# Layer norms, cross-attention, residual and top-1 routed gated expert feed-forward

A Trainium2 kernel in raw Bass, and a series of changes to it. Each change is traced through the code, then its result is given.

The kernel takes 2048 tokens as four chunks of four 128-row tiles, and the tensor, scalar, vector and GPSIMD engines walk the same `SCHEDULE` of 24 steps per chunk. Over these steps the tensor engine issues scores for the next chunk, transposed scores and value products for the current one, and output projection, transposes and router matmuls for tiles of the chunk before. For tiles below 12 these last stages share the PSUM tensors `work_ps[0]` and `work_ps[1]`, which the scalar and vector engines read back; the last four tiles use separate PSUM pairs. After routing, one-hot matmuls assign tokens to 23 slot tiles, which are gathered from DRAM, passed through their expert in four quarters and scattered to the output. Explicit semaphores, each counting completed stages, order every hand-over between engines.

## The inputs

The reference program's inputs, by name, type and shape:

~~~text
x: float32 [2, 1024, 256]
ctx_1024: float32 [2, 154, 256]
condB_tau: float32 [2]
fside_BxS2_0: float32 [2, 154]
L0_xcond_Wq: float32 [256, 256]
L0_xcond_bq: float32 [256]
L0_xcond_Wk: float32 [256, 256]
L0_xcond_bk: float32 [256]
L0_xcond_Wv: float32 [256, 256]
L0_xcond_bv: float32 [256]
L0_xcond_Wo: float32 [256, 256]
L0_xcond_bo: float32 [256]
L0_ffn_router_w: float32 [256, 8]
L0_ffn_router_b: float32 [8]
L0_ffn_w1: float32 [8, 256, 2048]
L0_ffn_b1: float32 [8, 2048]
L0_ffn_w2: float32 [8, 1024, 256]
L0_ffn_b2: float32 [8, 256]
~~~

## The kernel

This version passes the check below. Parts that the changes do not touch are left out, as marked.

~~~python
from contextlib import ExitStack
import numpy as np
import concourse.bass as bass
from concourse import mybir
ALU = mybir.AluOpType
ACT = mybir.ActivationFunctionType
AX_X = mybir.AxisListType.X
F32 = mybir.dt.float32
BF16 = mybir.dt.bfloat16
I32 = mybir.dt.int32
U32 = mybir.dt.uint32
P = 128
BATCH, SEQ, DIM = 2, 1024, 256
HEADS, HDIM = 16, 16
CTX = 154
CTX_PAD = 160
HEAD_ROWS = 128
REST = CTX - HEAD_ROWS
EXPERTS, HIDDEN = 8, 1024
EPS = 1e-5
SCALE = HDIM ** -0.5
TOKENS = BATCH * SEQ
TILES = TOKENS // P
CHUNK = 512
CHUNKS = TOKENS // CHUNK
TPC = CHUNK // P
KD = DIM // P
GROUPS = HEADS // 4
SLOT_TILES = TOKENS // P + EXPERTS - 1
QUARTERS = 4
HQ = HIDDEN // QUARTERS
KH = HQ // P
HIDDEN_BLOCKS = 2 * KH
BANK = 512
Q_PARTS = (0, 0, 1, 1, 0, 2)
K_PARTS = (0, 1, 0, 1, 2, 0)
SPLIT = len(Q_PARTS) * HDIM
STACK = SPLIT + 3
STACK_T = STACK + 3
HEADS_PER_BANK = BANK // CTX
SCORE_BANKS = -(-HEADS // HEADS_PER_BANK)
UNITS_PER_GROUP = 5
UNITS = GROUPS * UNITS_PER_GROUP
EXPERT_W = KD * 2 * HQ + KH * DIM
EARLY_EXPERTS = 2
MAX_AT = 1
UNIT_AT = 5
OUT_PERIOD = 4
TURN_O, NORMALISE, TURN_ON, COPY_ON, PROJECT, RESIDUAL, NORM2, TURN_X2, COPY_X2, ROUTE, LOGITS = 2, 3, 4, 5, 5, 6, 8, 10, 11, 12, 13
Q_AT = {2: (0, 3), 3: (0, 14)}
PROBS = 6
WARM_UPS = 20
GATHERS = 4
RING = 3
def constants():
    p = np.arange(P)
    parts = {
        "ident": np.eye(P),
        "upper": (p[:, None] < p[None, :]) * 1.0,
        "slot_in_tile": np.tile(p, (P, 1)),
        "first_expert": np.tile(EXPERTS - np.arange(EXPERTS), (P, 1)),
        "tile_starts": np.tile(np.arange(TILES) * P, (P, 1)),
        "slot_tile": np.tile(np.arange(SLOT_TILES), (P, 1)),
        "tile_of_token": np.tile(np.arange(TILES), (P, 1)),
        "row": p[:, None],
        "one8": np.ones((P, EXPERTS)),
        "spare_row": TOKENS + np.stack([np.tile(p[:, None], (1, SLOT_TILES)),
                                        P * np.arange(SLOT_TILES)[None, :] + p[:, None]], axis=1).reshape(P, -1),
        "carry": np.tile((np.arange(EXPERTS * TILES) % TILES > 0) * 1.0, (P, 1)),
        "rest_rows": ((p[:, None] // 32 == np.arange(4)[None, :]) & (p[:, None] % 32 < REST)) * 1.0,
    }
    at, spans = 0, {}
    for name, a in parts.items():
        spans[name] = (at, at + a.shape[1])
        at += a.shape[1]
    return np.concatenate([np.asarray(a, np.float32) for a in parts.values()], axis=1), spans
CONSTANTS, SPANS = constants()
def build(nc, x, ctx_t, tau, delta, wq, bq, wk, bk, wv, bv, wo, bo, rw, rb, weights, b1, b2, const, ones, minus_ones, out,
# ... lines 79 to 81 left out
    with ctx:
        def sb(name, shape, dt=F32, stack=ctx):
            return stack.enter_context(nc.sbuf_tensor(name, shape, dt))
        def bank(name):
            return ctx.enter_context(nc.psum_tensor(name, [P, BANK], F32))
        def sem(name):
            return ctx.enter_context(nc.semaphore(name))
        consts = sb("consts", [P, CONSTANTS.shape[1]])
        slot_row = sb("slot_row", [P, 2, SLOT_TILES], U32)
        tile_expert = sb("tile_expert", [1, SLOT_TILES], I32)
        def const_of(name):
            return consts[:, SPANS[name][0]:SPANS[name][1]]
        ident = const_of("ident")
# ... lines 95 to 118 left out
        row_buf = sb("row_buf", [P, TPC, 2 * DIM], stack=early)
        x2n_t = sb("x2n_t", [P, TPC, KD, P], stack=early)
        bo_sb = sb("bo_sb", [P, DIM], stack=early)
        wo_sb = sb("wo_sb", [P, KD, DIM], stack=early)
        rw_sb = sb("rw_sb", [P, KD, EXPERTS], stack=early)
        rb_sb = sb("rb_sb", [P, EXPERTS], stack=early)
        bq_sb = sb("bq_sb", [P, KD], stack=early)
        bk_sb = sb("bk_sb", [P, KD], stack=early)
# ... lines 127 to 131 left out
        rstd1 = sb("rstd1", [P, TILES], stack=early)
        stats2 = sb("stats2", [P, TILES, 6], stack=early)
        mv2 = sb("mv2", [P, TILES, 2], stack=early)
        var2 = sb("var2", [P, TILES], stack=early)
        rstd2 = sb("rstd2", [P, TILES], stack=early)
        warm = sb("warm", [P, CHUNK], BF16, early)
        minus_half = sb("minus_half", [P, TPC], stack=early)
        logits = sb("logits", [P, TILES, EXPERTS], stack=early)
        upper_b = sb("upper_b", [P, P], BF16, early)
        lanes_b = sb("lanes_b", [P, P], BF16, early)
        ones_b = sb("ones_b", [P, P], BF16, early)
        setup = early.enter_context(ExitStack())
        v_tmp = sb("v_tmp", [P, BATCH, 2, DIM], stack=setup)
        ctx_sb = sb("ctx_sb", [P, KD, BATCH, CTX_PAD], stack=setup)
        k_full = sb("k_full", [P, BATCH, KD, CTX_PAD], stack=setup)
        k_rest = sb("k_rest", [P, BATCH, KD, CTX_PAD], stack=setup)
        k_split = sb("k_split", [P, BATCH, KD, 3, CTX_PAD], BF16, setup)
        delta_sb = sb("delta_sb", [BATCH, CTX], stack=setup)
        delta_rest = sb("delta_rest", [BATCH, CTX], stack=setup)
# ... lines 151 to 269 left out
        def stack_slot(c):
            return (c + 2) % 3
        def out_ps(t):
            n = t % TPC if t >= TILES - TPC else 0
            return (work_ps, score_ps, st_ps, o_ps)[n]
        def slot_used(sem_of, engine, n, j):
            if j < RING:
                back = j + SLOT_TILES - max(i for i in range(SLOT_TILES) if i % RING == j)
            else:
                back = RING
            if not isinstance(n, int) or n >= back:
                engine.wait_ge(sem_of, n - back + 1)
        STEPS = SCORE_BANKS * TPC
        SCHEDULE = [(c, i) for c in range(-1, CHUNKS) for i in range(STEPS)] + [(CHUNKS, 0), (CHUNKS, 1)]
        def due(c, i, step):
            chunk, n = divmod(STEPS * (c - 1) + i - step, STEPS)
            return [TPC * chunk + n // OUT_PERIOD] if 0 <= chunk < CHUNKS - 1 and n in range(0, TPC * OUT_PERIOD, OUT_PERIOD) else []
        def unit_due(c, i, lag):
            chunk, unit = divmod(STEPS * c + i - UNIT_AT - lag, STEPS)
            return [(chunk, unit)] if 0 <= chunk < CHUNKS and unit < UNITS else []
        def q_due(c, i, step):
            return [chunk for chunk, at in Q_AT.items() if (c, i) == (at[0], at[1] + step)]
        @block.sync
        def _(sp):
# ... lines 294 to 303 left out
            sp.dma_start(wv_sb[:, :, :], wv.rearrange("(k p) n -> p k n", p=P)).then_inc(s_v_inputs, 16)
            sp.dma_start(bv_sb[:, :], bv.rearrange("(o n) -> o n", o=1).to_broadcast([P, DIM])).then_inc(s_v_inputs, 16)
            for c in range(1, CHUNKS):
                sp.dma_start(x_sb[:, TPC * c:TPC * (c + 1), :],
                             x[CHUNK * c:CHUNK * (c + 1), :].rearrange("(t p) d -> p t d", p=P)).then_inc(s_x[c], 16)
            sp.dma_start(wo_sb[:, :, :], wo.rearrange("(k p) n -> p k n", p=P)).then_inc(s_out_weights, 16)
            sp.dma_start(bo_sb[:, :], bo.rearrange("(o n) -> o n", o=1).to_broadcast([P, DIM])).then_inc(s_out_weights, 16)
            sp.dma_start(rw_sb[:, :, :], rw.rearrange("(k p) n -> p k n", p=P)).then_inc(s_out_weights, 16)
            sp.dma_start(rb_sb[:, :], rb.rearrange("(o n) -> o n", o=1).to_broadcast([P, EXPERTS])).then_inc(s_out_weights, 16)
            sp.dma_start(b1_sb[:, :, :], b1.rearrange("p (e m) -> p e m", m=HIDDEN_BLOCKS)).then_inc(s_biases, 16)
            for n in range(3):
# ... lines 315 to 319 left out
            def store_q(c):
                sp.wait_ge(q_low, c + 1)
                sp.dma_start(q_parts[c].rearrange("(m p) w s -> p m (w s)", p=P),
                             q_split[:, :, :, :].rearrange("p m w s -> p m (w s)")).then_inc(q_stored, 16)
            def load_q(c):
                sp.wait_ge(q_stored, 16 * (c + 1))
                if c >= 3:
                    sp.wait_ge(st_ready, UNITS * (c - 2))
                for n, part in enumerate(Q_PARTS):
                    src = q_parts[c][:, part, :].rearrange("(h d) s -> d h s", d=HDIM)
                    sp.dma_start(q_stack[HDIM * n:HDIM * (n + 1), stack_slot(c), :, :], src).then_inc(q_loaded[c], 16)
            def store_k(b):
                sp.wait_ge(k_split_done, b + 1)
                sp.dma_start(k_parts[b].rearrange("(m p) w s -> p m (w s)", p=P),
                             k_split[:, b, :, :, :].rearrange("p m w s -> p m (w s)")).then_inc(k_stored[b], 16)
            def load_k(b):
                src = d_parts[b].rearrange("w (o s) -> w o s", o=1).to_broadcast([3, HEADS, CTX])
                sp.dma_start(k_stack[SPLIT:STACK, b, :, 0:CTX], src).then_inc(k_loaded[b], 16)
                sp.wait_ge(k_stored[b], 16)
                for n, part in enumerate(K_PARTS):
                    src = k_parts[b][:, part, 0:CTX].rearrange("(h d) s -> d h s", d=HDIM)
                    sp.dma_start(k_stack[HDIM * n:HDIM * (n + 1), b, :, 0:CTX], src).then_inc(k_loaded[b], 16)
            def store_rows(t):
                sp.wait_ge(ln2_done, t + 1)
                sp.dma_start(rows[P * t:P * (t + 1), :], row_buf[:, t % TPC, :]).then_inc(rows_stored[t % TPC], 16)
            def load_experts(q, first, last):
                for e in range(first, last):
                    sp.dma_start(w_sb[:, (q % 2) * EXPERTS + e, :], weights[q, :, e, :]).then_inc(s_quarter[q], 16)
# ... lines 348 to 360 left out
            for c in range(-1, CHUNKS):
# ... lines 362 to 367 left out
                if c == CHUNKS - 1:
                    sp.wait_ge(st_ready, UNITS * c)
                    sp.wait_ge(max_loaded, 3 * 16 * CHUNKS)
                    load_experts(0, EARLY_EXPERTS, EXPERTS - 1)
                if c >= 1:
                    for t in range(TPC):
                        store_rows(TPC * (c - 1) + t)
            sp.wait_ge(st_ready, UNITS * CHUNKS)
            load_experts(0, EXPERTS - 1, EXPERTS)
            for t in range(TILES - TPC, TILES):
                store_rows(t)
            sp.wait_ge(pv_done, UNITS * CHUNKS)
            sp.dma_start(b2_sb[:, :, :].rearrange("p e n -> p (e n)"),
                         b2.rearrange("(o n) -> o n", o=1).to_broadcast([P, EXPERTS * DIM])).then_inc(s_biases, 16)
            for q in range(QUARTERS):
                if q == 1:
# ... lines 384 to 393 left out
        def _(pool):
# ... lines 395 to 399 left out
            def power(var, rstd, mv, t0, n, signal):
                pool.tensor_scalar(var[:, t0:t0 + n], mv[:, t0:t0 + n, 1], EPS, None, ALU.add).then_inc(pool_step, 1)
                count[0] += 1
                pool.wait_ge(pool_step, count[0])
                pool.tensor_tensor(rstd[:, t0:t0 + n], var[:, t0:t0 + n], minus_half[:, 0:n],
                                   ALU.pow).then_inc(signal, 1)
            count = [0]
            def power1(c):
                pool.wait_ge(ln1_stats, c + 1)
                if c == 0:
                    pool.wait_ge(pool_ready, 2)
                power(var1, rstd1, mv1, TPC * c, TPC, rstd1_done)
            def add_bo(c):
                pool.wait_ge(ln1_done, c + 1)
                if c == 0:
                    pool.wait_ge(s_out_weights, 64)
                at = x_sb[:, TPC * c:TPC * (c + 1), :]
                pool.tensor_tensor(at, at, bo_sb[:, :].rearrange("p (o n) -> p o n", o=1).to_broadcast([P, TPC, DIM]),
                                   ALU.add).then_inc(x_biased, 1)
            def power2(t):
                pool.wait_ge(ln2_stats, t + 1)
                power(var2, rstd2, mv2, t, 1, rstd2_done)
# ... lines 422 to 428 left out
            for b in range(BATCH):
                pool.wait_ge(v_copied, 2 * b + 1)
                pool.tensor_tensor(v_main[:, b, :, 0:HDIM], v_tmp[:, b, 0, :].rearrange("p (h d) -> p h d", d=HDIM),
                                   bv_sb[:, :].rearrange("p (h d) -> p h d", d=HDIM), ALU.add).then_inc(v_done, 1)
                pool.wait_ge(v_copied, 2 * b + 2)
                pool.tensor_tensor(v_tmp[:, b, 1, :], v_tmp[:, b, 1, :], bv_sb[:, :], ALU.add).then_inc(v_biased, 1)
                pool.wait_ge(v_biased, b + 1)
                pool.tensor_tensor(v_rest[:, b, :, :, 0:HDIM],
                                   v_tmp[:, b, 1, :].rearrange("p (g j d) -> p g j d", g=GROUPS, j=4), wide,
                                   ALU.mult).then_inc(v_done, 1)
                pool.tensor_copy(v_rest[:, b, :, :, HDIM],
                                 mask.rearrange("p (o j) -> p o j", o=1).to_broadcast([P, GROUPS, 4])).then_inc(v_done, 1)
            pool.memset(v_main[:, :, :, HDIM:HDIM + 1], 1.0).then_inc(v_done, 1)
            for c, i in SCHEDULE:
# ... lines 443 to 456 left out
            for n in range(TPC):
                pool.wait_ge(rows_stored[n], 16 * CHUNKS)
            def gather(j):
                if j >= GATHERS:
                    pool.wait_ge(xin_ready, j - GATHERS + 1)
                    pool.wait_ge(y_started, j - GATHERS + 1)
                pool.indirect_dma_start(slot_in[:, j % GATHERS, :], None, rows,
                                        bass.IndirectOffsetOnAxis(slot_row[:, 0, j:j + 1], 0)).then_inc(gathered[j % GATHERS], 16)
# ... lines 465 to 467 left out
            for j in range(SLOT_TILES):
                expert = pool.value_load(tile_expert[0:1, j:j + 1], min_val=0, max_val=EXPERTS - 1)
                pool.wait_ge(gathered[j % GATHERS], 16 * (j // GATHERS + 1))
                pool.tensor_tensor(y_acc[:, j, :], slot_in[:, j % GATHERS, DIM:2 * DIM],
                                   b2_sb[:, bass.ds(expert, 1), :].rearrange("p o n -> p (o n)"),
                                   ALU.add).then_inc(y_started, 1)
                if j + GATHERS < SLOT_TILES:
                    gather(j + GATHERS)
            for j in range(SLOT_TILES):
                pool.wait_ge(y_added, SLOT_TILES * (QUARTERS - 1) + j + 1)
                pool.indirect_dma_start(out, bass.IndirectOffsetOnAxis(slot_row[:, 1, j:j + 1], 0), y_acc[:, j, :],
                                        None).then_inc(s_out, 16)
            pool.wait_ge(s_out, 16 * SLOT_TILES)
        @block.tensor
        def _(pe):
# ... lines 483 to 486 left out
            def turn_x(c):
                pe.wait_ge(ln1_done, c + 1)
                if c >= 1:
                    pe.wait_ge(q_rest_done, KD * c)
                if c >= 2:
                    pe.wait_ge(mt_copied, 1)
                for k in range(KD):
                    for t in range(TPC):
                        ins = pe.transpose(work_ps[k][:, P * t:P * (t + 1)], xn[:, c % 2, t, P * k:P * (k + 1)], ident)
                    ins.then_inc(xt_ready, 1)
# ... lines 497 to 505 left out
            def scores(c, i):
                n = STEPS * c + i
                if n == 0:
                    pe.wait_ge(pool_ready, 5)
                    pe.wait_ge(ones_loaded, 64)
                    pe.wait_ge(k_split_done, 1)
                if i == 0 and c in (0, 2):
                    pe.wait_ge(k_loaded[c // 2], 16 * (len(K_PARTS) + 1))
                if i == 0:
# ... lines 515 to 518 left out
                for h in range(first, min(first + HEADS_PER_BANK, HEADS)):
                    at = CTX * (h - first)
                    ins = pe.matmul(score_ps[n % 2][:, at:at + CTX], q_stack[0:STACK, stack_slot(c), h, P * t:P * (t + 1)],
                                    k_stack[0:STACK, c // 2, h, 0:CTX], start=True, stop=True)
                ins.then_inc(score_ready, 1)
            def turn_max(c):
                pe.wait_ge(max_parts, c + 1)
                pe.wait_ge(ident_ready, 1)
                if c >= 2:
                    pe.wait_ge(x2t_copied, TPC * (c - 1))
                pe.wait_ge(q_rest_done, KD * (CHUNKS if c >= 1 else 2))
                turned = work_ps[1][0:3 * HEADS, 0:CHUNK // 2].bitcast(BF16)
                for t in range(TPC):
                    ins = pe.transpose(turned[:, P * t:P * (t + 1)],
                                       max_split[:, t, :, :].rearrange("p w h -> p (w h)"), ident_b)
                ins.then_inc(mt_ready, 1)
            def scores_t(c, u):
                n = UNITS * c + u
                if n == 0:
# ... lines 538 to 543 left out
                if j < 0:
                    for j in range(4):
                        ins = pe.matmul(st_ps[n % 2][32 * j:32 * j + 32, :],
                                        k_stack[0:STACK_T, c // 2, 4 * g + j, HEAD_ROWS:CTX_PAD],
                                        q_stack[0:STACK_T, stack_slot(c), 4 * g + j, :], start=True, stop=True)
                else:
                    ins = pe.matmul(st_ps[n % 2][:, :], k_stack[0:STACK_T, c // 2, 4 * g + j, 0:HEAD_ROWS],
                                    q_stack[0:STACK_T, stack_slot(c), 4 * g + j, :], start=True, stop=True)
# ... lines 552 to 560 left out
            def values(c, g):
                group = GROUPS * c + g
                n = UNITS_PER_GROUP * group + 1
                pe.wait_ge(probs_ready, n + 4)
                for j in range(4):
                    pe.matmul(o_ps[group % 2][32 * j:32 * j + 32, :], v_main[:, c // 2, 4 * g + j, :],
                              probs[:, (n + j) % PROBS, :], start=False, stop=True,
                              skip_group_check=True).then_inc(pv_done, 1)
            def turn_o(t):
                c = t // TPC
                pe.wait_ge(o_copied, GROUPS * (c + 1))
                if t > 0 and t % TPC == 0:
                    pe.wait_ge(logits_done, t)
                elif t > 0 and c < CHUNKS - 1:
                    pe.wait_ge(x2_done, t)
                if c == CHUNKS - 1:
                    pe.wait_ge(max_done, STEPS * CHUNKS)
                    pe.wait_ge(probs_ready, UNITS * CHUNKS)
                pe.wait_ge(q_rest_done, KD * CHUNKS)
                for g in range(GROUPS):
                    ins = pe.transpose(out_ps(t)[0][:, P * g:P * (g + 1)],
                                       attn_t[:, c % 2, g, P * (t % TPC):P * (t % TPC + 1)], ident)
                ins.then_inc(o_turned, 1)
            def turn_on(t):
                pe.wait_ge(on_ready, t + 1)
                if t > 0 and t % TPC == 0:
                    pe.wait_ge(x2t_copied, t)
                elif t % TPC >= 2 and t < TILES - TPC:
                    pe.wait_ge(x2t_copied, t - 1)
                pe.wait_ge(mt_copied, min(t // TPC + 2, CHUNKS))
                for k in range(KD):
                    ins = pe.transpose(out_ps(t)[1][:, P * k:P * (k + 1)], attn[:, t % TPC, P * k:P * (k + 1)], ident)
                ins.then_inc(on_turned, 1)
            def project_out(t):
                pe.wait_ge(on_copied, t + 1)
                if t % TPC >= 2 and t < TILES - TPC:
                    pe.wait_ge(logits_done, t - 1)
                if t == 0:
                    pe.wait_ge(s_out_weights, 64)
                for k in range(KD):
                    ins = pe.matmul(out_ps(t)[0][:, 0:DIM], attn_nt[:, t % TPC, k, :], wo_sb[:, k, :],
                                    start=(k == 0), stop=(k == KD - 1))
                ins.then_inc(proj_ready, 1)
            def turn_x2(t):
                pe.wait_ge(ln2_done, t + 1)
                if t % TPC < TPC - 1 and t < TILES - TPC:
                    pe.wait_ge(on_copied, t + 2)
                for k in range(KD):
                    ins = pe.transpose(out_ps(t)[1][:, P * k:P * (k + 1)], row_buf[:, t % TPC, P * k:P * (k + 1)], ident)
                ins.then_inc(x2t_ready, 1)
            def route(t):
                pe.wait_ge(x2t_copied, t + 1)
                if t % TPC < TPC - 2 and t < TILES - TPC:
                    pe.wait_ge(on_ready, t + 3)
                elif t < TILES - TPC:
                    pe.wait_ge(x2_done, TPC * (t // TPC + 1))
                    pe.wait_ge(logits_done, t)
                else:
                    pe.wait_ge(x2_done, t + 1)
                for k in range(KD):
                    ins = pe.matmul(out_ps(t)[0][:, 0:EXPERTS], x2n_t[:, t % TPC, k, :], rw_sb[:, k, :],
                                    start=(k == 0), stop=(k == KD - 1))
                ins.then_inc(logits_ready, 1)
            turn_x(0)
            project_q(0)
            pe.wait_ge(s_k_inputs, 64)
            for b, ps in enumerate((score_ps, o_ps)):
                for m in range(KD):
                    for k in range(KD):
                        ins = pe.matmul(ps[m][:, 0:CTX_PAD], wk_sb[:, k, P * m:P * (m + 1)], ctx_sb[:, k, b, :],
# ... lines 631 to 646 left out
            for c, i in SCHEDULE:
                for chunk in q_due(c, i, 0):
                    turn_x(chunk)
                for chunk in q_due(c, i, 1):
                    project_q(chunk)
                if c + 1 < CHUNKS:
                    scores(c + 1, i)
                for chunk, unit in unit_due(c, i, 0):
                    scores_t(chunk, unit)
                for chunk, unit in unit_due(c, i, 1):
                    if unit % UNITS_PER_GROUP == 0:
                        values_rest(chunk, unit // UNITS_PER_GROUP)
                    if unit % UNITS_PER_GROUP == UNITS_PER_GROUP - 1:
                        values(chunk, unit // UNITS_PER_GROUP)
                if 0 <= c < CHUNKS and i == MAX_AT:
                    turn_max(c)
                for at, step in ((ROUTE, route), (TURN_O, turn_o), (PROJECT, project_out), (TURN_X2, turn_x2),
                                 (TURN_ON, turn_on)):
                    for t in due(c, i, at):
                        step(t)
            for step in (turn_o, turn_on, project_out, turn_x2, route):
                for t in range(TILES - TPC, TILES):
                    step(t)
            pe.wait_ge(onehot_done, 1)
            hot = onehot_b[:, :, :].rearrange("p t e -> p (t e)")
            pe.matmul(score_ps[0][:, 0:TILES * EXPERTS], upper_b[:, :], hot, start=True, stop=True).then_inc(count_ready, 1)
            pe.matmul(score_ps[1][:, 0:TILES * EXPERTS], ones_b[:, :], hot, start=True, stop=True).then_inc(count_ready, 1)
            for t in range(TILES):
                pe.wait_ge(hots_done, 2 + t + 1)
                ins = pe.matmul(st_ps[0][:, 0:3 * SLOT_TILES], lane_hot[:, t, :],
                                tile_hot[:, t, :, :].rearrange("p w j -> p (w j)"), start=(t == 0), stop=(t == TILES - 1))
            ins.then_inc(info_ready, 1)
            experts = [None] * SLOT_TILES
            def load_expert(j):
                experts[j] = pe.value_load(tile_expert[0:1, j:j + 1], min_val=0, max_val=EXPERTS - 1)
            def turn_in(j):
                pe.wait_ge(gathered[j % GATHERS], 16 * (j // GATHERS + 1))
                if j >= 2:
                    pe.wait_ge(xin_copied, j - 1)
                for k in range(KD):
                    ins = pe.transpose(xin_ps[j % 2][:, P * k:P * (k + 1)], slot_in[:, j % GATHERS, P * k:P * (k + 1)], ident)
                ins.then_inc(xin_ready, 1)
# ... lines 689 to 729 left out
        def _(act):
            def copy_xt(c):
                for k in range(KD):
                    act.wait_ge(xt_ready, KD * c + k + 1)
                    if c >= 1 and k == 0:
                        act.wait_ge(q_ready, KD * c)
                    act.activation(xn_t[:, k, :], work_ps[k][:, :], ACT.Copy).then_inc(xt_copied, 1)
# ... lines 737 to 745 left out
            def copy_max(c):
                act.wait_ge(mt_ready, c + 1)
                if c >= 2:
                    act.wait_ge(max_loaded, 3 * 16 * (c - 1))
                act.activation(max_t[0:3 * HEADS, c % 2, :], work_ps[1][0:3 * HEADS, 0:CHUNK // 2].bitcast(BF16),
                               ACT.Copy).then_inc(mt_copied, 1)
            def load_max(c):
                act.wait_ge(mt_copied, c + 1)
                for part in range(3):
                    act.dma_start(q_stack[STACK + part:STACK + part + 1, stack_slot(c), :, :],
                                  max_t[HEADS * part:HEADS * (part + 1), c % 2, :]).then_inc(max_loaded, 16)
            def exps(c, u):
                n = UNITS * c + u
                act.wait_ge(st_ready, n + 1)
                if n >= PROBS:
                    act.wait_ge(pv_done, n - PROBS + 1)
                act.activation(probs[:, n % PROBS, :], st_ps[n % 2][:, :], ACT.Exp, scale=SCALE).then_inc(probs_ready, 1)
            def copy_o(c, g):
                group = GROUPS * c + g
                act.wait_ge(pv_done, UNITS_PER_GROUP * (group + 1))
                if c >= 2:
                    act.wait_ge(o_turned, TPC * (c - 1))
                act.activation(attn_t[:, c % 2, g, :], o_ps[group % 2][:, :], ACT.Copy).then_inc(o_copied, 1)
            def copy_on(t):
                act.wait_ge(on_turned, t + 1)
                if t >= TPC:
                    act.wait_ge(proj_ready, t - TPC + 1)
                act.activation(attn_nt[:, t % TPC, :, :].rearrange("p k n -> p (k n)"), out_ps(t)[1][:, 0:DIM],
                               ACT.Copy).then_inc(on_copied, 1)
            def copy_x2(t):
                act.wait_ge(x2t_ready, t + 1)
                if t >= TPC:
                    act.wait_ge(logits_ready, t - TPC + 1)
                act.activation(x2n_t[:, t % TPC, :, :].rearrange("p k n -> p (k n)"), out_ps(t)[1][:, 0:DIM],
                               ACT.Copy).then_inc(x2t_copied, 1)
            copy_xt(0)
            q_highs(0)
            copy_xt(1)
            q_highs(1)
            for b in range(BATCH):
                for ps, dst in ((st_ps, v_tmp[:, b, 0, :]), (o_ps, v_tmp[:, b, 1, :])):
                    act.wait_ge(v_ready, 2 * b + (1 if ps is st_ps else 2))
                    act.activation(dst, ps[b][:, 0:DIM], ACT.Copy).then_inc(v_copied, 1)
            for c, i in SCHEDULE:
# ... lines 790 to 808 left out
            def copy_in(j):
                act.wait_ge(xin_ready, j + 1)
                act.activation(slot_xt[:, j, :, :].rearrange("p k n -> p (k n)"), xin_ps[j % 2][:, 0:DIM],
                               ACT.Copy).then_inc(xin_copied, 1)
            def move_w1(n, j, buffer):
                slot_used(h_ready, act, n, j)
                act.activation(w1_now[:, j % RING, :, :].rearrange("p k n -> p (k n)"),
                               w_sb[:, bass.ds(buffer + experts[j], 1), 0:KD * 2 * HQ].rearrange("p o n -> p (o n)"),
                               ACT.Copy).then_inc(w1_moved, 1)
            def gates(n, j):
                slot_used(u_ready, act, n, j)
                act.wait_ge(biased, n + 1)
                act.activation(gate[:, j % RING, :, :], hidden[:, j % RING, KH:2 * KH, :], ACT.Sigmoid).then_inc(gate_ready, 1)
            def load_expert(j):
                experts[j] = act.value_load(tile_expert[0:1, j:j + 1], min_val=0, max_val=EXPERTS - 1)
# ... lines 824 to 852 left out
        def _(dve):
            count = [0]
            def step(ins):
                ins.then_inc(dve_step, 1)
                count[0] += 1
            def settle():
                dve.wait_ge(dve_step, count[0])
# ... lines 860 to 885 left out
            def rest_of_q(c):
                for m in range(KD):
                    dve.wait_ge(q_high, KD * c + m + 1)
                    dve.scalar_tensor_tensor(q_rest[:, m, :], work_ps[m][:, :], bq_sb[:, m:m + 1], q_split[:, m, 0, :],
                                             ALU.add, ALU.subtract).then_inc(q_rest_done, 1)
                dve.wait_ge(q_rest_done, KD * (c + 1))
                step(dve.tensor_copy(q_split[:, :, 1, :], q_rest[:, :, :]))
                settle()
                dve.tensor_tensor(q_split[:, :, 2, :], q_rest[:, :, :], q_split[:, :, 1, :],
                                  ALU.subtract).then_inc(q_low, 1)
            def split_k(b, ps):
                for m in range(KD):
                    dve.wait_ge(k_ready, KD * b + m + 1)
                    step(dve.tensor_scalar(k_full[:, b, m, :], ps[m][:, 0:CTX_PAD], bk_sb[:, m:m + 1], tau_sb[:, b:b + 1],
                                           ALU.add, ALU.mult))
                split3(k_full[:, b, :, :], k_rest[:, b, :, :], k_split[:, b, :, 0, :], k_split[:, b, :, 1, :],
                       k_split[:, b, :, 2, :], k_split_done)
# ... lines 903 to 910 left out
            rest_of_q(0)
            dve.wait_ge(s_k_inputs, 64)
            split_k(0, score_ps)
            split_k(1, o_ps)
            rest_of_q(1)
            dve.wait_ge(s_consts, 16)
            dve.tensor_copy(ident_b, ident).then_inc(ident_ready, 1)
            step(dve.tensor_copy(upper_b[:, :], const_of("upper")))
            step(dve.memset(ones_b[:, :], 1.0))
            step(dve.tensor_copy(lanes_b[:, :], const_of("slot_in_tile")))
            def maxes(c, i):
                n = STEPS * c + i
                t, first = i // SCORE_BANKS, HEADS_PER_BANK * (i % SCORE_BANKS)
                k = min(HEADS_PER_BANK, HEADS - first)
                dve.wait_ge(score_ready, n + 1)
                dve.tensor_reduce(row_max[:, c % 2, t, first:first + k],
                                  score_ps[n % 2][:, 0:k * CTX].rearrange("p (h s) -> p h s", s=CTX), AX_X,
                                  ALU.max).then_inc(max_done, 1)
            def split_max(c):
                dve.wait_ge(max_done, STEPS * (c + 1))
                if c >= 1:
                    dve.wait_ge(mt_ready, c)
                split3(row_max[:, c % 2, :, :], max_rest[:, :, :], max_split[:, :, 0, :], max_split[:, :, 1, :],
                       max_split[:, :, 2, :], max_parts)
            def normalise(t):
                dve.wait_ge(o_turned, t + 1)
                o = out_ps(t)[0][:, :].rearrange("p (h n) -> p h n", n=32)
                step(dve.reciprocal(inverse[:, t % TPC, :], o[:, :, HDIM]))
                settle()
                if t >= TPC:
                    dve.wait_ge(on_turned, t - TPC + 1)
                dve.tensor_tensor(attn[:, t % TPC, :].rearrange("p (h d) -> p h d", d=HDIM), o[:, :, 0:HDIM],
                                  inverse[:, t % TPC, :].rearrange("p (h o) -> p h o", o=1).to_broadcast([P, HEADS, HDIM]),
                                  ALU.mult).then_inc(on_ready, 1)
            def residual(t):
                dve.wait_ge(proj_ready, t + 1)
# ... lines 947 to 949 left out
                if t >= TPC:
                    dve.wait_ge(rows_stored[t % TPC], 16 * (t // TPC))
                    dve.wait_ge(x2t_ready, t - TPC + 1)
                dve.tensor_tensor(row_buf[:, t % TPC, DIM:2 * DIM], out_ps(t)[0][:, 0:DIM], x_sb[:, t, :],
                                  ALU.add).then_inc(x2_done, 1)
            def stats2_of(t):
                dve.wait_ge(x2_done, t + 1)
                step(dve.bn_stats(stats2[:, t, :], row_buf[:, t % TPC, DIM:2 * DIM]))
                settle()
                dve.bn_aggr(mv2[:, t, :], stats2[:, t, :]).then_inc(ln2_stats, 1)
            def norm2(t):
                dve.wait_ge(rstd2_done, t + 1)
                dve.tensor_scalar(row_buf[:, t % TPC, 0:DIM], row_buf[:, t % TPC, DIM:2 * DIM], mv2[:, t, 0:1],
                                  rstd2[:, t:t + 1], ALU.subtract, ALU.mult).then_inc(ln2_done, 1)
            def logits_of(t):
                dve.wait_ge(logits_ready, t + 1)
                if t == 0:
                    dve.wait_ge(s_out_weights, 64)
                dve.tensor_tensor(logits[:, t, :], out_ps(t)[0][:, 0:EXPERTS], rb_sb[:, :], ALU.add).then_inc(logits_done, 1)
            for c, i in SCHEDULE:
                for chunk in q_due(c, i, 2):
                    rest_of_q(chunk)
                for at, do in ((LOGITS, logits_of), (NORMALISE, normalise), (RESIDUAL, residual), (NORM2, norm2)):
                    for t in due(c, i, at):
                        do(t)
                if c + 1 < CHUNKS:
                    maxes(c + 1, i)
                    if i == STEPS - 1:
                        split_max(c + 1)
                for t in due(c, i, RESIDUAL):
                    stats2_of(t)
                if i == 8 and c + 3 < CHUNKS:
                    stats1_of(c + 3)
                if i == 10 and c + 3 < CHUNKS:
                    norm1(c + 3)
            for do in (normalise, residual, stats2_of, norm2, logits_of):
                for t in range(TILES - TPC, TILES):
                    do(t)
            def wide_e(ap):
                return ap.rearrange("p (t o) -> p t o", o=1).to_broadcast([P, TILES, EXPERTS])
            def row_e(ap):
                return ap.rearrange("p (o e) -> p o e", o=1).to_broadcast([P, TILES, EXPERTS])
            dve.wait_ge(logits_done, TILES)
            step(dve.tensor_reduce(best[:, :], logits[:, :, :], AX_X, ALU.max))
            settle()
# ... lines 995 to 1021 left out
            step(dve.tensor_tensor(place[:, :, :], score_ps[0][:, 0:TILES * EXPERTS].rearrange("p (t e) -> p t e", e=EXPERTS),
                                   upto[:, :, :].rearrange("p e t -> p t e"), ALU.add))
            settle()
            step(dve.tensor_tensor(place[:, :, :], place[:, :, :], row_e(start_slot[:, :]), ALU.add))
            settle()
            step(dve.tensor_tensor(place[:, :, :], place[:, :, :], onehot[:, :, :], ALU.mult))
            settle()
            step(dve.tensor_reduce(slot[:, :], place[:, :, :], AX_X, ALU.add))
            settle()
            def wide_j(ap):
                return ap.rearrange("p (t o) -> p t o", o=1).to_broadcast([P, TILES, SLOT_TILES])
            def row_j(ap):
                return ap.rearrange("p (o j) -> p o j", o=1).to_broadcast([P, TILES, SLOT_TILES])
            step(dve.tensor_scalar(slot_lane[:, :], slot[:, :], 1.0 / P, None, ALU.mult))
            step(dve.tensor_scalar(row_f[:, 0, :], const_of("slot_tile"), 1.0, None, ALU.add))
            settle()
            step(dve.tensor_tensor(passed[:, :, :], wide_j(slot_lane[:, :]), row_j(row_f[:, 0, :]), ALU.is_ge))
            settle()
            step(dve.tensor_reduce(slot_tile_of[:, :], passed[:, :, :], AX_X, ALU.add))
            settle()
            step(dve.scalar_tensor_tensor(slot_lane[:, :], slot_tile_of[:, :], -float(P), slot[:, :], ALU.mult, ALU.add))
            step(dve.tensor_tensor(tile_hot[:, :, 2, :], wide_j(slot_tile_of[:, :]), row_j(const_of("slot_tile")), ALU.is_equal))
            settle()
            dve.tensor_tensor(tile_hot[:, :, 0, :], tile_hot[:, :, 2, :], wide_j(const_of("tile_of_token")),
                              ALU.mult).then_inc(hots_done, 1)
            dve.tensor_scalar(tile_hot[:, :, 1, :], tile_hot[:, :, 2, :], const_of("row"), None, ALU.mult).then_inc(hots_done, 1)
            for t in range(TILES):
                dve.tensor_scalar(lane_hot[:, t, :], lanes_b[:, :], slot_lane[:, t:t + 1], None,
                                  ALU.is_equal).then_inc(hots_done, 1)
            step(dve.tensor_tensor(ended[:, :, :],
                                   const_of("slot_tile").rearrange("p (j o) -> p j o", o=1).to_broadcast([P, SLOT_TILES, EXPERTS]),
                                   last_tile[:, :].rearrange("p (o e) -> p o e", o=1).to_broadcast([P, SLOT_TILES, EXPERTS]),
                                   ALU.is_ge))
            settle()
            step(dve.tensor_reduce(expert_f[:, :], ended[:, :, :], AX_X, ALU.add))
            settle()
            dve.tensor_scalar(tile_expert[:, :], expert_f[0:1, :], float(EXPERTS - 1), None, ALU.min).then_inc(routed, 1)
            dve.wait_ge(info_ready, 1)
            step(dve.tensor_copy(flat(slot_info[:, :, :]), st_ps[0][:, 0:3 * SLOT_TILES]))
            settle()
            step(dve.scalar_tensor_tensor(row_f[:, 0, :], slot_info[:, 0, :], float(P), slot_info[:, 1, :], ALU.mult, ALU.add))
            step(dve.tensor_scalar(unused[:, :], slot_info[:, 2, :], -1.0, 1.0, ALU.mult, ALU.add))
            settle()
            def both(ap):
                return ap.rearrange("p (o j) -> p o j", o=1).to_broadcast([P, 2, SLOT_TILES])
            step(dve.tensor_tensor(spare[:, :, :], both(unused[:, :]),
                                   const_of("spare_row").rearrange("p (w j) -> p w j", w=2), ALU.mult))
            settle()
            dve.tensor_tensor(slot_row[:, :, :], spare[:, :, :], both(row_f[:, 0, :]), ALU.add).then_inc(routed, 1)
            experts = [None] * SLOT_TILES
            def bias(n, j, first):
                slot_used(u_ready, dve, n, j)
                dve.wait_ge(h_ready, n + 1)
                b1_now = b1_sb[:, bass.ds(first + experts[j], 1), :].rearrange("p o (m n) -> p (o m) n", n=1)
                dve.tensor_tensor(hidden[:, j % RING, :, :], h_ps[j % RING][:, :].rearrange("p (m n) -> p m n", n=P),
                                  b1_now.to_broadcast([P, HIDDEN_BLOCKS, P]), ALU.add).then_inc(biased, 1)
            def gated(n, j):
                slot_used(y_ready, dve, n, j)
                dve.wait_ge(gate_ready, n + 1)
                dve.tensor_tensor(act_ut[:, j % RING, :, :], hidden[:, j % RING, 0:KH, :], gate[:, j % RING, :, :],
                                  ALU.mult).then_inc(u_ready, 1)
            def add_y(n, j, known=None):
                dve.wait_ge(y_ready, n + 1)
                if known is not None and known < SLOT_TILES:
                    dve.wait_ge(y_started, j + 1)
                dve.tensor_tensor(y_acc[:, j, :], y_ps[j % RING][:, 0:DIM], y_acc[:, j, :], ALU.add).then_inc(y_added, 1)
            dve.wait_ge(s_biases, 32)
            dve.wait_ge(routed, 2)
# ... lines 1090 to 1111 left out
def kernel(**inputs):
# ... lines 1113 to 1119 left out
    arrays = {
# ... lines 1121 to 1134 left out
        "minus_ones": np.tile(np.where(np.arange(CTX_PAD) < CTX, -1.0, 0.0).astype(mybir.dt.np(BF16)),
# ... lines 1136 to 1139 left out
    for name, value in arrays.items():
        value = np.ascontiguousarray(value)
        feeds[f"in_{name}_dram"] = value
        args.append(nc.dram_tensor(f"in_{name}_dram", value.shape, mybir.dt.from_np(value.dtype), kind="ExternalInput").ap())
    args.append(nc.dram_tensor("out_dram", (TOKENS + P * SLOT_TILES, DIM), F32, kind="ExternalOutput").ap())
    args.append(nc.dram_tensor("q_parts", (CHUNKS, DIM, 3, CHUNK), BF16).ap())
    args.append(nc.dram_tensor("k_parts", (BATCH, DIM, 3, CTX_PAD), BF16).ap())
    args.append(nc.dram_tensor("d_parts", (BATCH, 3, CTX), BF16).ap())
    args.append(nc.dram_tensor("rows", (TOKENS + P, 2 * DIM), F32).ap())
# ... lines 1149 to 1152 left out
~~~

## The check

Each version is built for the chip and then run in the instruction-level simulator with its race detector on. The run must end, and the outputs must be finite and agree with the reference within bounds. A version can fail by a data race (a PSUM bank conflict among them), a semaphore race, a deadlock, NaN or inf, wrong values, a read of memory that it has not written, or a refusal by the build. The simulator fills memory that was never written with NaN and refuses most reads of bytes that still belong to an earlier tile.

## Change 1, to the kernel above

This one passes the check and is taken as given; a later change starts from it.

~~~diff
--- before.py
+++ after.py
@@ -43,13 +43,13 @@
 UNITS = GROUPS * UNITS_PER_GROUP
 EXPERT_W = KD * 2 * HQ + KH * DIM
 EARLY_EXPERTS = 2
-MAX_AT = 1
+MAX_AT = 0
 UNIT_AT = 5
 OUT_PERIOD = 4
 TURN_O, NORMALISE, TURN_ON, COPY_ON, PROJECT, RESIDUAL, NORM2, TURN_X2, COPY_X2, ROUTE, LOGITS = 2, 3, 4, 5, 5, 6, 8, 10, 11, 12, 13
 Q_AT = {2: (0, 3), 3: (0, 14)}
 PROBS = 6
-WARM_UPS = 20
+WARM_UPS = 24
 GATHERS = 4
 RING = 3
 def constants():
@@ -583,18 +583,16 @@
                 ins.then_inc(o_turned, 1)
             def turn_on(t):
                 pe.wait_ge(on_ready, t + 1)
-                if t > 0 and t % TPC == 0:
-                    pe.wait_ge(x2t_copied, t)
+                if t >= TPC and t % TPC == 0:
+                    pe.wait_ge(logits_done, t)
                 elif t % TPC >= 2 and t < TILES - TPC:
-                    pe.wait_ge(x2t_copied, t - 1)
+                    pe.wait_ge(logits_done, t - 1)
                 pe.wait_ge(mt_copied, min(t // TPC + 2, CHUNKS))
                 for k in range(KD):
                     ins = pe.transpose(out_ps(t)[1][:, P * k:P * (k + 1)], attn[:, t % TPC, P * k:P * (k + 1)], ident)
                 ins.then_inc(on_turned, 1)
             def project_out(t):
                 pe.wait_ge(on_copied, t + 1)
-                if t % TPC >= 2 and t < TILES - TPC:
-                    pe.wait_ge(logits_done, t - 1)
                 if t == 0:
                     pe.wait_ge(s_out_weights, 64)
                 for k in range(KD):
~~~

## Change 2, on top of change 1

~~~diff
--- before.py
+++ after.py
@@ -46,7 +46,7 @@
 MAX_AT = 0
 UNIT_AT = 5
 OUT_PERIOD = 4
-TURN_O, NORMALISE, TURN_ON, COPY_ON, PROJECT, RESIDUAL, NORM2, TURN_X2, COPY_X2, ROUTE, LOGITS = 2, 3, 4, 5, 5, 6, 8, 10, 11, 12, 13
+TURN_O, NORMALISE, TURN_ON, COPY_ON, PROJECT, RESIDUAL, NORM2, TURN_X2, COPY_X2, ROUTE, LOGITS = 2, 3, 4, 5, 5, 6, 8, 10, 11, 11, 12
 Q_AT = {2: (0, 3), 3: (0, 14)}
 PROBS = 6
 WARM_UPS = 24
@@ -138,7 +138,6 @@
         minus_half = sb("minus_half", [P, TPC], stack=early)
         logits = sb("logits", [P, TILES, EXPERTS], stack=early)
         upper_b = sb("upper_b", [P, P], BF16, early)
-        lanes_b = sb("lanes_b", [P, P], BF16, early)
         ones_b = sb("ones_b", [P, P], BF16, early)
         setup = early.enter_context(ExitStack())
         v_tmp = sb("v_tmp", [P, BATCH, 2, DIM], stack=setup)
@@ -525,7 +524,7 @@
                 pe.wait_ge(max_parts, c + 1)
                 pe.wait_ge(ident_ready, 1)
                 if c >= 2:
-                    pe.wait_ge(x2t_copied, TPC * (c - 1))
+                    pe.wait_ge(logits_done, TPC * (c - 1))
                 pe.wait_ge(q_rest_done, KD * (CHUNKS if c >= 1 else 2))
                 turned = work_ps[1][0:3 * HEADS, 0:CHUNK // 2].bitcast(BF16)
                 for t in range(TPC):
@@ -569,9 +568,7 @@
             def turn_o(t):
                 c = t // TPC
                 pe.wait_ge(o_copied, GROUPS * (c + 1))
-                if t > 0 and t % TPC == 0:
-                    pe.wait_ge(logits_done, t)
-                elif t > 0 and c < CHUNKS - 1:
+                if 1 <= t <= TILES - TPC:
                     pe.wait_ge(x2_done, t)
                 if c == CHUNKS - 1:
                     pe.wait_ge(max_done, STEPS * CHUNKS)
@@ -608,15 +605,8 @@
                 ins.then_inc(x2t_ready, 1)
             def route(t):
                 pe.wait_ge(x2t_copied, t + 1)
-                if t % TPC < TPC - 2 and t < TILES - TPC:
-                    pe.wait_ge(on_ready, t + 3)
-                elif t < TILES - TPC:
-                    pe.wait_ge(x2_done, TPC * (t // TPC + 1))
-                    pe.wait_ge(logits_done, t)
-                else:
-                    pe.wait_ge(x2_done, t + 1)
                 for k in range(KD):
-                    ins = pe.matmul(out_ps(t)[0][:, 0:EXPERTS], x2n_t[:, t % TPC, k, :], rw_sb[:, k, :],
+                    ins = pe.matmul(out_ps(t)[1][:, 0:EXPERTS], x2n_t[:, t % TPC, k, :], rw_sb[:, k, :],
                                     start=(k == 0), stop=(k == KD - 1))
                 ins.then_inc(logits_ready, 1)
             turn_x(0)
@@ -658,7 +648,7 @@
                         values(chunk, unit // UNITS_PER_GROUP)
                 if 0 <= c < CHUNKS and i == MAX_AT:
                     turn_max(c)
-                for at, step in ((ROUTE, route), (TURN_O, turn_o), (PROJECT, project_out), (TURN_X2, turn_x2),
+                for at, step in ((TURN_O, turn_o), (PROJECT, project_out), (TURN_X2, turn_x2), (ROUTE, route),
                                  (TURN_ON, turn_on)):
                     for t in due(c, i, at):
                         step(t)
@@ -669,8 +659,8 @@
             hot = onehot_b[:, :, :].rearrange("p t e -> p (t e)")
             pe.matmul(score_ps[0][:, 0:TILES * EXPERTS], upper_b[:, :], hot, start=True, stop=True).then_inc(count_ready, 1)
             pe.matmul(score_ps[1][:, 0:TILES * EXPERTS], ones_b[:, :], hot, start=True, stop=True).then_inc(count_ready, 1)
+            pe.wait_ge(hots_done, 1)
             for t in range(TILES):
-                pe.wait_ge(hots_done, 2 + t + 1)
                 ins = pe.matmul(st_ps[0][:, 0:3 * SLOT_TILES], lane_hot[:, t, :],
                                 tile_hot[:, t, :, :].rearrange("p w j -> p (w j)"), start=(t == 0), stop=(t == TILES - 1))
             ins.then_inc(info_ready, 1)
@@ -915,7 +905,6 @@
             dve.tensor_copy(ident_b, ident).then_inc(ident_ready, 1)
             step(dve.tensor_copy(upper_b[:, :], const_of("upper")))
             step(dve.memset(ones_b[:, :], 1.0))
-            step(dve.tensor_copy(lanes_b[:, :], const_of("slot_in_tile")))
             def maxes(c, i):
                 n = STEPS * c + i
                 t, first = i // SCORE_BANKS, HEADS_PER_BANK * (i % SCORE_BANKS)
@@ -963,7 +952,7 @@
                 dve.wait_ge(logits_ready, t + 1)
                 if t == 0:
                     dve.wait_ge(s_out_weights, 64)
-                dve.tensor_tensor(logits[:, t, :], out_ps(t)[0][:, 0:EXPERTS], rb_sb[:, :], ALU.add).then_inc(logits_done, 1)
+                dve.tensor_tensor(logits[:, t, :], out_ps(t)[1][:, 0:EXPERTS], rb_sb[:, :], ALU.add).then_inc(logits_done, 1)
             for c, i in SCHEDULE:
                 for chunk in q_due(c, i, 2):
                     rest_of_q(chunk)
@@ -1038,14 +1027,17 @@
             step(dve.tensor_reduce(slot_tile_of[:, :], passed[:, :, :], AX_X, ALU.add))
             settle()
             step(dve.scalar_tensor_tensor(slot_lane[:, :], slot_tile_of[:, :], -float(P), slot[:, :], ALU.mult, ALU.add))
-            step(dve.tensor_tensor(tile_hot[:, :, 2, :], wide_j(slot_tile_of[:, :]), row_j(const_of("slot_tile")), ALU.is_equal))
-            settle()
-            dve.tensor_tensor(tile_hot[:, :, 0, :], tile_hot[:, :, 2, :], wide_j(const_of("tile_of_token")),
-                              ALU.mult).then_inc(hots_done, 1)
-            dve.tensor_scalar(tile_hot[:, :, 1, :], tile_hot[:, :, 2, :], const_of("row"), None, ALU.mult).then_inc(hots_done, 1)
-            for t in range(TILES):
-                dve.tensor_scalar(lane_hot[:, t, :], lanes_b[:, :], slot_lane[:, t:t + 1], None,
-                                  ALU.is_equal).then_inc(hots_done, 1)
+            step(dve.tensor_tensor(passed[:, :, :], wide_j(slot_tile_of[:, :]), row_j(const_of("slot_tile")), ALU.is_equal))
+            settle()
+            step(dve.tensor_tensor(lane_hot[:, :, :],
+                                   slot_lane[:, :].rearrange("p (t o) -> p t o", o=1).to_broadcast([P, TILES, P]),
+                                   const_of("slot_in_tile").rearrange("p (o n) -> p o n", o=1).to_broadcast([P, TILES, P]),
+                                   ALU.is_equal))
+            step(dve.tensor_tensor(tile_hot[:, :, 0, :], passed[:, :, :], wide_j(const_of("tile_of_token")), ALU.mult))
+            step(dve.tensor_scalar(tile_hot[:, :, 1, :], passed[:, :, :], const_of("row"), None, ALU.mult))
+            step(dve.tensor_copy(tile_hot[:, :, 2, :], passed[:, :, :]))
+            settle()
+            dve.sem_inc(hots_done, 1)
             step(dve.tensor_tensor(ended[:, :, :],
                                    const_of("slot_tile").rearrange("p (j o) -> p j o", o=1).to_broadcast([P, SLOT_TILES, EXPERTS]),
                                    last_tile[:, :].rearrange("p (o e) -> p o e", o=1).to_broadcast([P, SLOT_TILES, EXPERTS]),
~~~

The change moves route's output to out_ps(t)[1], runs ROUTE and LOGITS a step earlier, trims waits, removes lanes_b, and builds lane_hot whole behind one hots_done increment. Two things are to be checked: whether logits_of has read work_ps[1] before the next turn_x2, turn_on or turn_max overwrites it, and whether hots_done rises only after lane_hot and tile_hot are fully written.

For tile k of a chunk, `route` and `logits_of` run at steps 4k + 11 and 4k + 12. The next writers of `work_ps[1]` are `turn_on` of tile 2 at 12, `turn_on` of tile 3 at 16, `turn_x2` of tile 3 at 22, and `turn_max` at step 0 or, after tile 11, `turn_on(12)`. The `turn_on` calls of tiles 2 and 3 await `logits_done` >= t - 1, `turn_on(12)` awaits 12, and `turn_max` awaits `TPC * (c - 1)`; each count includes the preceding `logits_of`, which opens its vector step ahead of `maxes`. `turn_x2` of tile 3 awaits `ln2_done` >= t + 1 instead. That `norm2` runs at vector step 20, where `(LOGITS, logits_of)` places tile 2's read ahead of it. The Trainium skill, page "PSUM — Partial Sum Buffer", gives VectorE a strict FIFO queue, so the read precedes the signal. `route` no longer writes `work_ps[0]`, so the waits that it and `turn_o` lose guard nothing there, and `x2t_copied` >= t + 1 ends the read of `work_ps[1]` in front of `route`.

`lane_hot` and the three planes of `tile_hot` are written by four `step()` calls. `settle()` awaits their completion increments, and only then does `dve.sem_inc(hots_done, 1)` run. The tensor queue awaits 1 before all 16 matmuls, so each one reads finished operands.

Verdict: it passes the check.

Result: the version passed the check.

## Change 3, to the kernel above

~~~diff
--- before.py
+++ after.py
@@ -43,7 +43,7 @@
 UNITS = GROUPS * UNITS_PER_GROUP
 EXPERT_W = KD * 2 * HQ + KH * DIM
 EARLY_EXPERTS = 2
-MAX_AT = 1
+MAX_AT = 0
 UNIT_AT = 5
 OUT_PERIOD = 4
 TURN_O, NORMALISE, TURN_ON, COPY_ON, PROJECT, RESIDUAL, NORM2, TURN_X2, COPY_X2, ROUTE, LOGITS = 2, 3, 4, 5, 5, 6, 8, 10, 11, 12, 13
~~~

The change sets MAX_AT to 0, so that turn_max(c) is issued at the first step of chunk c instead of the second. Two things are to be checked: whether max_parts can reach c + 1 without tensor-queue work that follows turn_max, and whether copy_x2 has read work_ps[1] before turn_max overwrites it at the new step.

`turn_max(c)` awaits `max_parts` >= c + 1. The vector queue calls `split_max(c)` at step 23 of chunk c - 1, with `max_done` >= 24(c + 1) and, for c >= 1, `mt_ready` >= c. The last of those maxima needs `scores(c, 23)`, issued at that same step 23, and `mt_ready` reaches c through `turn_max(c - 1)`, a whole chunk earlier. `logits_of` of tile 3, whose `route` now follows `turn_max` at step 0, stands at vector step 1, behind `split_max(c)`. Nothing issued after `turn_max` is needed for its count.

`work_ps[1]` last received `turn_x2` of tile 3, issued at step 22 (12 + 10). `copy_x2` is its reader and raises `x2t_copied`. For c = 2 and 3 `turn_max` still awaits 4 and 8, so all tiles up to chunk c - 2, the last to use the bank, have been copied out. For c = 0 and 1 the earlier contents belong to the query stage, and `q_rest_done` >= 4 and 8 covers `rest_of_q`. The overtaken `route` writes `out_ps(t)[0]`, which is `work_ps[0]`, so the swapped order brings no shared bank.

Verdict: it passes the check.

Result: the version passed the check.

## Change 4, on top of change 2

~~~diff
--- before.py
+++ after.py
@@ -659,8 +659,8 @@
             hot = onehot_b[:, :, :].rearrange("p t e -> p (t e)")
             pe.matmul(score_ps[0][:, 0:TILES * EXPERTS], upper_b[:, :], hot, start=True, stop=True).then_inc(count_ready, 1)
             pe.matmul(score_ps[1][:, 0:TILES * EXPERTS], ones_b[:, :], hot, start=True, stop=True).then_inc(count_ready, 1)
-            pe.wait_ge(hots_done, 1)
             for t in range(TILES):
+                pe.wait_ge(hots_done, 2 + t + 1)
                 ins = pe.matmul(st_ps[0][:, 0:3 * SLOT_TILES], lane_hot[:, t, :],
                                 tile_hot[:, t, :, :].rearrange("p w j -> p (w j)"), start=(t == 0), stop=(t == TILES - 1))
             ins.then_inc(info_ready, 1)
~~~

The change replaces the single hots_done wait before the slot-info matmuls with a wait inside the loop for 2 + t + 1. Two things are to be checked: whether the increments of hots_done on the vector queue add up to the count awaited for every t, and whether lane_hot[:, t, :] and tile_hot[:, t, :, :] are complete when each matmul reads them.

The loop asks for `hots_done` >= 3 at t = 0 and rises to 18 at t = 15. On the vector queue the writes of `lane_hot` and `tile_hot` go through `step()`, which raises `dve_step`. `hots_done` is raised behind them by `dve.sem_inc(hots_done, 1)`, which stands outside any loop. The count is 1 when t = 0 asks for 3.

The tensor queue stops in front of the first slot matmul. `info_ready` is attached to the last of the 16 matmuls, so it stays at 0. The vector queue goes on to write `tile_expert`, raising `routed` to 1, and then parks at `dve.wait_ge(info_ready, 1)`. It can add nothing more to `hots_done`, and the `slot_row` write that carries the second `routed` increment lies behind that wait. `turn_in` lies behind the stopped loop, so `xin_ready` stays at 0.

The operands themselves are complete, because `settle()` precedes the increment. The tensor queue needs the vector queue, which needs `info_ready` from the tensor queue, and neither can move.

Verdict: it deadlocks.

Result: the version deadlocked.

~~~text
DeadlockException: Deadlock detected!
simulate(): machine quiescent with 42 timeline(s) still parked — deadlock:
  core 0 I-186: parked on SemWait { wait: SyncWait { sync_type: semaphore, id: 187, ant_name: Some("xin_ready"), wait_mode: sem_ge_imm, wait_value: Some(2), wait_reg: None }, receive_overhead_ns: 0 }
  core 0 I-2133: parked on DeviceAcquire { device: Engine { engine: PE, component: WAIT_STAGE }, role: OTHER, parts: DeviceParts { mask: 65535, mode: 0 } }
  core 0 I-2133: parked on SemWait { wait: SyncWait { sync_type: semaphore, id: 184, ant_name: Some("hots_done"), wait_mode: sem_ge_imm, wait_value: Some(3), wait_reg: None }, receive_overhead_ns: 29 }
  core 0 I-2135: parked on DeviceAcquire { device: Engine { engine: PE, component: WAIT_STAGE }, role: OTHER, parts: DeviceParts { mask: 65535, mode: 0 } }
[cut]
~~~
